# A change to a kernel

A Trainium2 kernel in raw Bass. Each change is traced through the code before it is run; then its result is given, and at the end why.

## The inputs

From the reference program:

~~~python
kernel_name = 'mk_decoder_preln_d4_seqx_r8_9bbc5f'
~~~

The reference program's inputs, by name, type and shape:

~~~text
x: float32 [8, 128, 128]
ctx_2048: float32 [8, 120, 256]
mask_BxS2_if0: int32 [8, 120]
mask_BxS2_ik0: int32 [8, 120]
L0_attn_W_Q: float32 [128, 128]
L0_attn_W_K: float32 [128, 128]
L0_attn_W_V: float32 [128, 128]
L0_attn_W_O: float32 [128, 128]
L0_xattn_W_in: float32 [128, 128]
L0_xattn_b_in: float32 [128]
L0_xattn_g_res: float32 [128]
L0_xattn_g_init: float32 [256]
L0_ffn_gate_w: float32 [128, 8]
L0_ffn_gate_b: float32 [8]
L0_ffn_w1: float32 [8, 128, 512]
L0_ffn_b1: float32 [8, 512]
L0_ffn_w2: float32 [8, 512, 128]
L0_ffn_b2: float32 [8, 128]
L1_attn_ln1_g: float32 [128]
L1_attn_ln1_b: float32 [128]
L1_attn_ln2_g: float32 [128]
L1_attn_ln2_b: float32 [128]
L1_attn_W1: float32 [128, 512]
L1_attn_b1: float32 [512]
L1_attn_W2: float32 [512, 128]
L1_attn_b2: float32 [128]
L1_xattn_b: float32 [1]
L1_ffn_router_w: float32 [8, 128]
L1_ffn_router_b: float32 [8]
L1_ffn_lang_w: float32 [4, 128]
L1_ffn_lang_b: float32 [4]
L1_ffn_w1: float32 [8, 128, 512]
L1_ffn_b1: float32 [8, 512]
L1_ffn_w2: float32 [8, 512, 128]
L1_ffn_b2: float32 [8, 128]
L2_attn_W_in: float32 [128, 512]
L2_attn_conv_w: float32 [4, 256, 256]
L2_attn_conv_b: float32 [256]
L2_attn_W_x: float32 [256, 96]
L2_attn_W_dt: float32 [64, 256]
L2_attn_b_dt: float32 [256]
L2_attn_A_log: float32 [256, 16]
L2_attn_D: float32 [256]
L2_attn_W_out: float32 [256, 128]
L2_xattn_Wq: float32 [128, 1024]
L2_xattn_Wkv: float32 [256, 2048]
L2_xattn_null_kv: float32 [2, 64]
L2_xattn_Wout: float32 [1024, 128]
L2_xattn_ln_scale: float32 [128]
L2_xattn_ln_bias: float32 [128]
L2_ffn_shared_w1: float32 [256, 128]
L2_ffn_shared_w2: float32 [128, 256]
L2_ffn_expert_w1: float32 [8, 256, 128]
L2_ffn_expert_w2: float32 [8, 128, 256]
L2_ffn_router_w: float32 [8, 128]
L2_ffn_ln_gamma: float32 [128]
L2_ffn_ln_beta: float32 [128]
L3_attn_w_qkv: float32 [128, 384]
L3_attn_w_out: float32 [128, 128]
L3_xattn_W_in: float32 [128, 128]
L3_xattn_b_in: float32 [128]
L3_xattn_g_res: float32 [128]
L3_xattn_g_init: float32 [256]
L3_ffn_Wg: float32 [128, 8]
L3_ffn_bg: float32 [8]
L3_ffn_W1: float32 [8, 128, 512]
L3_ffn_b1: float32 [8, 512]
L3_ffn_W2: float32 [8, 512, 128]
L3_ffn_b2: float32 [8, 128]
~~~

## The kernel

This version passes the check below. Parts that the changes do not touch are left out, as marked.

~~~python
from contextlib import ExitStack
import numpy as np
import concourse.bass as bass
from concourse import mybir
F32 = mybir.dt.float32
BF16 = mybir.dt.bfloat16
I32 = mybir.dt.int32
U16 = mybir.dt.uint16
ACT = mybir.ActivationFunctionType
ALU = mybir.AluOpType
AX = mybir.AxisListType
P = 128
B, S, D = 8, 128, 128
TOK = B * S
M, CTX = 120, 256
LN_EPS = 1e-5
HALF = 512
DEPOOL_EPS = 0.001
NEG = -1e30
PT0, OB, MB = 4, 6, 7
class Signal:
    def __init__(self, sem):
        self.sem, self.total = sem, 0
    def take(self, count):
        base = self.total
        self.total += count
        return Share(self.sem, base)
class Share:
    def __init__(self, sem, base):
        self.sem, self.base = sem, base
    def upto(self, n):
        return self.sem, n + self.base
class Chain:
    def __init__(self, eng, sem):
        self.eng, self.sem, self.base, self.n = eng, sem, 0, 0
        self.i, self.per = None, 0
    def step(self, ins):
        ins.then_inc(self.sem, 1)
        self.n += 1
    def settle(self):
        if self.i is None:
            if self.base + self.n:
                self.eng.wait_ge(self.sem, self.base + self.n)
        else:
            self.eng.wait_ge(self.sem, self.i * self.per + (self.base + self.n))
    def link(self, ins):
        self.step(ins)
        self.settle()
    def enter(self, i, per):
        self.base, self.n, self.i, self.per = self.base + self.n, 0, i, per
# ... lines 51 to 56 stand in the diff
    shape[axis] = n
    return new.to_broadcast(shape)
class Norm:
    def __init__(self, k, src=None, again=False, eps=LN_EPS):
        self.k, self.src, self.again, self.eps = k, k.x if src is None else src, again, eps
        self.var_ready = k.sig["var_ready"].take(1)
        self.rstd_ready = k.sig["rstd_ready"].take(1)
        self.xn_ready = k.sig["xn_ready"].take(B)
    def vector(self, dve):
        k = self.k
        k.dchain.settle()
        dve.tensor_scalar(k.var_eps[:, :], k.mv[:, :, 1], self.eps, None, ALU.add).then_inc(self.var_ready.sem, 1)
        dve.wait_ge(*self.rstd_ready.upto(1))
        for b in range(B):
            dve.tensor_scalar(k.xn[:, b, :], self.src[:, b, :], k.mv[:, b, 0:1], k.rstd[:, b:b + 1],
                              ALU.subtract, ALU.mult).then_inc(self.xn_ready.sem, 1)
# ... lines 73 to 85 left out
def token_stats(k, dve, src, bs):
    for b in bs:
        k.dchain.step(dve.bn_stats(k.bn[:, b, :], src[:, b, :]))
    k.dchain.settle()
    for b in bs:
        k.dchain.step(dve.bn_aggr(k.mv[:, b, :], k.bn[:, b, :]))
class Turn:
    def __init__(self, k, norm):
        self.k, self.norm = k, norm
        self.turned = k.sig["x_turned"].take(2)
        self.xT_ready = k.sig["xnT_ready"].take(2)
# ... lines 97 to 103 left out
    def scalar(self, act, scale=1.0, bias=0.0):
        k = self.k
        for h in range(2):
            act.wait_ge(*self.turned.upto(h + 1))
            act.activation(k.xnT[:, h * HALF:(h + 1) * HALF], k.ps[:, PT0 + h, :], ACT.Identity,
                           scale=scale, bias=bias).then_inc(self.xT_ready.sem, 1)
class Attention:
    UNITS = 4
    def __init__(self, k, norm, turn, kind):
        self.k, self.norm, self.turn, self.kind = k, norm, turn, kind
        self.H = 8 if kind == "context" else 16
        self.dh = D // self.H
        self.per = self.H // self.UNITS
# ... lines 117 to 381 stand in the diff
        self.nf = 2 if kind == "bit" else 4
        self.func = {"gelu": ACT.Gelu, "bit": ACT.Silu}.get(kind, ACT.Relu)
        self.routed = kind != "dense"
        self.b2 = kind in ("relu", "gelu", "gate")
        self.first = {"dense": -2, "bit": 2}.get(kind, 0)
        self.items = {"dense": 2, "bit": 18}.get(kind, 16)
        sig = k.sig
# ... lines 389 to 394 left out
        if kind in ("relu", "gelu", "gate"):
# ... lines 396 to 407 left out
        if kind in ("gelu", "gate", "bit"):
# ... lines 409 to 499 left out
        if self.kind in ("gelu", "gate", "bit"):
# ... lines 501 to 562 left out
    def add(self, dve, i, p, acc):
        k = self.k
        for h in range(2):
# ... lines 566 to 568 left out
            if p == "shared" or self.kind == "dense":
                ins = dve.tensor_tensor(acc[:, 4 * h:4 * h + 4, :], acc[:, 4 * h:4 * h + 4, :],
                                        k.ps[:, 4 + h, :].rearrange("s (b d) -> s b d", d=D), ALU.add)
            else:
                for j in range(4):
                    t = 4 * h + j
                    ins = dve.scalar_tensor_tensor(acc[:, t, :], k.ps[:, 4 + h, j * P:(j + 1) * P],
# ... lines 576 to 616 left out
        last = dve.tensor_reduce(k.rank[:, :, :], k.more[:, :, :, :], AX.X, ALU.add)
# ... lines 618 to 637 left out
        self.k, self.norm, self.turn, self.w_inT, self.pooled, self.nth = k, norm, turn, w_inT, pooled, nth
        self.pooled_in = k.sig["dp_pooled_in"].take(1)
        self.y_done = k.sig["dp_y_done"].take(2)
# ... lines 641 to 653 left out
    def vector(self, dve):
        k = self.k
        dve.wait_ge(*self.pooled_in.upto(1))
        for h in range(2):
            dve.wait_ge(*self.y_done.upto(h + 1))
            k.dchain.link(dve.tensor_tensor(k.x[:, 4 * h:4 * h + 4, :], k.x[:, 4 * h:4 * h + 4, :],
                                            k.ps[:, h, :].rearrange("s (b d) -> s b d", d=D), ALU.add))
            token_stats(k, dve, k.x, range(4 * h, 4 * h + 4))
class AfterNorm:
    def __init__(self, k, norm, gain, bias):
        self.k, self.norm, self.gain, self.bias = k, norm, gain, bias
# ... lines 665 to 668 left out
    def vector(self, dve):
        k, c = self.k, self.k.dchain
        dve.wait_ge(*self.norm.xn_ready.upto(B))
        dve.wait_ge(*self.bias_in.upto(1))
        for h in range(2):
            q = slice(4 * h, 4 * h + 4)
            c.link(dve.tensor_tensor(k.xn[:, q, :], k.xn[:, q, :], bcast(self.gain, 1, 4), ALU.mult))
            c.link(dve.tensor_tensor(k.x[:, q, :], k.x[:, q, :], k.xn[:, q, :], ALU.add))
            token_stats(k, dve, k.x, range(4 * h, 4 * h + 4))
class DenseStart:
    def __init__(self, k, norm):
        self.k, self.norm = k, norm
        self.ready = k.sig["dense_start"].take(1)
# ... lines 682 to 687 left out
    def vector(self, dve):
        dve.wait_ge(*self.ready.upto(1))
# ... lines 690 to 692 left out
        self.k, self.norm, self.turn = k, norm, turn
        sig = k.sig
# ... lines 695 to 718 left out
        self.y_done = [t(f"y_done{c}", self.N) for c in range(2)]
# ... lines 720 to 740 left out
        for out, w, rows, sig in ((4, k.mb_wx[:, :, 0:64], 64, self.dl_done), (6, k.wx3[:, :, :], 96, self.bc_done)):
# ... lines 742 to 752 left out
        for bank in range(4, 8):
# ... lines 754 to 835 left out
        src = k.ps[:, 6:8, :].rearrange("p a n -> p (a n)")
# ... lines 837 to 908 left out
class WideCross:
    H, DH, T = 16, 64, M + 1
    def __init__(self, k, norm, turn):
        self.k, self.norm, self.turn = k, norm, turn
        sig = k.sig
# ... lines 914 to 918 left out
        self.q_ready = sig["at_kv_ready"].take(B)
        self.k_ready = sig["wc_k_ready"].take(B)
        self.v_ready = sig["at_v_ready"].take(B)
        self.s_done = sig["at_s_done"].take(4 * B)
        self.max_ready = sig["at_max_ready"].take(4 * B)
        self.p_ready = sig["at_p_ready"].take(4 * B)
        self.pt_done = sig["at_pt_done"].take(4 * B)
        self.ptv_ready = sig["at_ptv_ready"].take(2 * B)
        self.pta_ready = sig["at_pta_ready"].take(2 * B)
        self.av_done = sig["wc_av_done"].take(4 * B)
        self.o_ready = sig["wc_o_ready"].take(4 * B)
        self.oT_done = sig["wc_oT_done"].take(2 * B)
        self.oT_ready = sig["wc_oT_ready"].take(2 * B)
        self.y_done = sig["at_y_done"].take(B)
# ... lines 933 to 975 left out
    def project(self, pe, i, p):
# ... lines 977 to 999 left out
    def scores(self, pe, i, p, u):
        k = self.k
        b = 2 * i + p
        if u == 0:
            pe.wait_ge(*self.q_ready.upto(2 * i + 2))
            pe.wait_ge(*self.k_ready.upto(2 * i + 2))
            pe.wait_ge(*self.v_ready.upto(2 * i + 2))
        if p:
            pe.wait_ge(*self.p_ready.upto(8 * i + u + 1))
        r = slice(64 * (u % 2), 64 * (u % 2) + 64)
        for j in range(4):
            c = 4 * (u // 2) + j
            m = pe.matmul(k.ps[:, u, j * P:j * P + self.T], k.qT[p][r, c, :], k.kT[p][r, c, :], start=True, stop=True)
        m.then_inc(self.s_done.sem, 1)
    def values(self, pe, i, p):
        k = self.k
        b = 2 * i + p
        def turn(u):
            pe.wait_ge(*self.p_ready.upto(4 * b + u + 1))
            ready = self.pta_ready if u % 2 else self.ptv_ready
            pe.wait_ge(*ready.upto(2 * b + u // 2))
            for j in range(4):
                t = pe.transpose(k.ps[0:self.T, PT0 + u % 2, j * P:(j + 1) * P], k.p[p][:, 4 * u + j, 0:self.T], k.ident)
            t.then_inc(self.pt_done.sem, 1)
        def times_v(u):
            ready = self.pta_ready if u % 2 else self.ptv_ready
            pe.wait_ge(*ready.upto(2 * b + u // 2 + 1))
            pe.wait_ge(*self.o_ready.upto(4 * b + u))
            w = self.DH + 1
            for j in range(4):
                h = 2 * (4 * (u // 2) + j) + u % 2
                m = pe.matmul(k.ps[:, OB, j * w:(j + 1) * w], k.pT[u % 2][0:self.T, j, :],
                              k.wv[p][0:self.T, h * w:(h + 1) * w], start=True, stop=True)
            m.then_inc(self.av_done.sem, 1)
# ... lines 1034 to 1043 left out
    def turn_out(self, pe, i, p, half):
        k = self.k
        b = 2 * i + p
        pe.wait_ge(*self.o_ready.upto(4 * b + 2 * half + 2))
        pe.wait_ge(*self.oT_ready.upto(2 * b + half))
        for j in range(4):
            t = pe.transpose(k.ps[:, MB, j * P:(j + 1) * P], k.wo_in[:, (4 * half + j) * P:(4 * half + j + 1) * P], k.ident)
        t.then_inc(self.oT_done.sem, 1)
    def out(self, pe, i, p):
        k = self.k
        b = 2 * i + p
        pe.wait_ge(*self.oT_ready.upto(2 * b + 2))
        pe.wait_ge(*self.y_ready.upto(b))
        pe.wait_ge(*self.o_ready.upto(4 * b + 4))
        for c in range(8):
            m = pe.matmul(k.ps[:, OB, 3 * P:4 * P], k.woT[:, c, :], k.wout[:, c, :], start=c == 0, stop=c == 7)
        m.then_inc(self.y_done.sem, 1)
    def vector(self, dve):
        k, c = self.k, self.k.dchain
        with dve.Fori(0, B // 2) as i:
# ... lines 1064 to 1071 left out
            for p in range(2):
                b = 2 * i + p
                for u in range(4):
                    dve.wait_ge(*self.s_done.upto(4 * b + u + 1))
                    hs = slice(4 * u, 4 * u + 4)
                    src = k.ps[:, u, :].rearrange("q (h t) -> q h t", t=P)[:, :, 0:self.T]
# ... lines 1078 to 1092 left out
    def turned(self, dve, b, u):
        k = self.k
        dve.wait_ge(*self.pt_done.upto(4 * b + u + 1))
        dve.wait_ge(*self.av_done.upto(4 * b + max(u - 1, 0)))
        dve.tensor_copy(k.pT[0][0:self.T, :, :].rearrange("t h q -> t (h q)"), k.ps[0:self.T, PT0, :])\
            .then_inc(self.ptv_ready.sem, 1)
    def outputs(self, dve, b, u):
        k, c = self.k, self.k.dchain
        w = self.DH + 1
# ... lines 1102 to 1110 stand in the diff
        k = self.k
        dve.wait_ge(*self.y_done.upto(b + 1))
        dve.tensor_copy(k.r[:, b, :], k.ps[:, OB, 3 * P:4 * P]).then_inc(self.y_ready.sem, 1)
    def scalar(self, act):
# ... lines 1115 to 1117 left out
        with act.Fori(0, B // 2) as i:
            for p in range(2):
                b = 2 * i + p
                act.wait_ge(*self.k_done.upto(b + 1))
                act.wait_ge(*self.s_done.upto(8 * i))
# ... lines 1123 to 1154 left out
    def turned_out(self, act, b, half):
        k = self.k
        act.wait_ge(*self.oT_done.upto(2 * b + half + 1))
        act.wait_ge(*self.y_done.upto(b))
        act.activation(k.woT[:, 4 * half:4 * half + 4, :].rearrange("p c t -> p (c t)"), k.ps[:, MB, :], ACT.Copy)\
            .then_inc(self.oT_ready.sem, 1)
# ... lines 1161 to 1168 left out
def constants():
# ... lines 1170 to 1183 left out
    causal = np.where(off >= 0, 0.0, NEG)
    band = np.where(np.abs(off) <= 32, 0.0, NEG)
# ... lines 1186 to 1190 left out
class Setup:
# ... lines 1192 to 1257 left out
    def vector_first(self, dve):
# ... lines 1259 to 1266 left out
        for j in range(2):
            src = k.wT[:, j, :].rearrange("p (h j) -> p h j", j=8)
# ... lines 1269 to 1338 left out
    def scalar_second(self, act):
        k = self.k
        for j in range(4):
            act.wait_ge(*self.ctx_turned.upto(j + 1))
            src = k.ps[:, j % 2, :].rearrange("p (b c t) -> p c b t", b=2, c=2)[:, :, :, 0:M]
            dst = k.ctxT[:, :, 2 * j * M:2 * (j + 1) * M].rearrange("p c (b t) -> p c b t", t=M)
# ... lines 1345 to 1371 left out
class BitWeights:
# ... lines 1373 to 1379 left out
    def vector(self, dve):
        k, c = self.k, self.k.dchain
        k.arrived(dve, "bit")
        for j, (raw, n, width) in enumerate(((k.bit_raw1, 18, P), (k.bit_raw2, 9, 2 * P))):
            sc = k.bit_scale[:, 18 * j:18 * j + n]
            c.link(dve.tensor_reduce(sc, raw[:, :, :], AX.X, ALU.add, apply_absolute_value=True))
            c.link(dve.tensor_scalar(sc, sc, 1.0 / width, 1e-5, ALU.mult, ALU.max))
        c.step(dve.tensor_scalar(k.bit_half[:, :], k.bit_scale[:, :], 0.5, None, ALU.mult))
        dve.tensor_scalar(k.bit_mhalf[:, :], k.bit_scale[:, :], -0.5, None, ALU.mult).then_inc(self.scale_ready.sem, 1)
    def pool(self, pool):
        k, c = self.k, self.k.pchain
        pool.wait_ge(*self.scale_ready.upto(1))
        for j, (raw, n, width) in enumerate(((k.bit_raw1, 18, P), (k.bit_raw2, 9, 2 * P))):
            for t in range(n):
# ... lines 1394 to 1398 left out
                last = pool.tensor_tensor(raw[:, t, :], k.bit_up[:, 0:width], k.bit_down[:, 0:width], ALU.subtract)
# ... lines 1400 to 1421 left out
class Arena:
    def __init__(self, tensor):
        self.tensor, self.at, self.most = tensor, 0, 0
    def take(self, *shape, dtype=F32):
# ... lines 1426 to 1435 left out
        elif len(shape) == 3:
            v = v.rearrange("p (a b c) -> p a b c", a=shape[0], b=shape[1])
        return v
    def rewind(self, at):
        self.at = at
# ... lines 1441 to 1447 stand in the diff
ff_l_ready ff_e_ready dp_pooled_in dp_y_done an_bias_in dense_start
mb_in_done mb_u_in mb_gate_ready mb_conv_done mb_u_ready mb_dl_done mb_dl_ready mb_bc_done mb_bc_ready mb_dt_done
mb_z_ready mb_lg_ready mb_du_ready mb_a_exp mb_started mb_pad_ready mb_b_done mb_c_done mb_c_ready mb_dA_ready0 mb_dA_ready1
mb_dbu_done mb_scanned0 mb_scanned1 mb_sc_ready0 mb_sc_ready1 mb_y_done0 mb_y_done1 mb_yg_ready mb_out_done
wc_q_done wc_k_done wc_k_ready wc_av_done wc_o_ready wc_oT_done wc_oT_ready
su_w_turned su_w_ready su_flipped su_small_turned su_small_ready su_idx_ready su_idx_turned su_idxT_ready
su_edges_ready su_count_done su_edge_ready su_plug_done su_plug_ready su_pick_ready su_pick_turned su_pickT_ready
# ... lines 1455 to 1461 stand in the diff
    "vector": {"ff_acc_done": 1, "at_kv_ready": 1, "at_ptv_ready": 1, "at_o_ready": 1, "at_res_done": 1,
# ... lines 1463 to 1469 stand in the diff
    with ctx:
        k = Kit()
        k.sig = {n: Signal(ctx.enter_context(nc.semaphore(n))) for n in SIGNALS}
        k.loads = {n: ctx.enter_context(nc.semaphore("ld_" + n)) for n in LOADS}
        k.ring_loaded = [Signal(ctx.enter_context(nc.semaphore(f"ring_loaded{p}"))) for p in range(2)]
        k.ring_copied = [Signal(ctx.enter_context(nc.semaphore(f"ring_copied{p}"))) for p in range(2)]
        preset = ctx.enter_context(nc.semaphore("preset"))
        stored = ctx.enter_context(nc.semaphore("stored"))
        chains = [ctx.enter_context(nc.semaphore(n)) for n in ("vector_chain", "scalar_chain", "pool_chain")]
# ... lines 1479 to 1482 left out
        keep = Arena(ctx.enter_context(nc.sbuf_tensor("keep", [P, KEEP_WORDS], F32)))
        work = Arena(ctx.enter_context(nc.sbuf_tensor("work", [P, WORK_WORDS], F32)))
        k.ps = ctx.enter_context(nc.psum_tensor("banks", [P, 8, HALF], F32))
        early = keep.take(3 * P + 6)
        k.ident, k.cosT, k.sinT = (early[:, j * P:(j + 1) * P] for j in range(3))
        k.head_of4, k.head_of2 = early[:, 3 * P:3 * P + 4], early[:, 3 * P + 4:3 * P + 6]
# ... lines 1489 to 1491 left out
        k.ident16, k.causal, k.band = (halves[:, j * P:(j + 1) * P] for j in range(3))
        k.sel = halves[0:96, 3 * P:35 * P]
        k.x, k.xn, k.r = (keep.take(B, D) for _ in range(3))
        k.xnT = keep.take(TOK)
        k.mv, k.bn = keep.take(B, 2), keep.take(B, 6)
        k.var_eps, k.rstd, k.root1, k.root2, k.ms = (keep.take(B) for _ in range(5))
        k.minus_half, k.ones = keep.take(1), keep.take(P)
# ... lines 1499 to 1510 left out
        k.l0_qk = [k.wT[:, 0, :], k.w_flip[:, 0, :], k.wT[:, 1, :], k.w_flip[:, 1, :]]
        k.l0_wvT, k.l0_woT = k.wT[:, 2, :], k.wT[:, 3, :]
        l3_qkv, k.l3_wo = keep.take(3 * D), keep.take(D)
        k.l3_qk, k.l3_wv = [l3_qkv[:, 0:D], l3_qkv[:, D:2 * D]], l3_qkv[:, 2 * D:3 * D]
        blocks = keep.take(3, TOK)
        k.b2_blocks = {n: blocks[0:64, j, :] for j, n in enumerate(("relu", "gelu", "gate"))}
        k.ctx, k.ctxT = keep.take(B * CTX), keep.take(2, B * M)
        k.pooled_raw = keep.take(B, D)
        k.key_row, k.key_b, k.null_k = keep.take(B * M), keep.take(1), keep.take(1)
# ... lines 1520 to 1530 left out
        at = keep.at
        k.bit_raw1, k.bit_raw2 = keep.take(18, P), keep.take(9, 2 * P)
        keep.rewind(at)
        k.wq, k.wkv, k.wout = keep.take(8 * P), keep.take(2, 2048), keep.take(8, D)
# ... lines 1535 to 1562 stand in the diff
        k.wv = [work.take(16 * 65) for _ in range(2)]
        k.cT = [work.take(2, M) for _ in range(2)]
        k.wo_in, k.woT = work.take(1024), work.take(8, P)
        work.rewind(0)
        k.gate, k.u = work.take(2, TOK), work.take(2, TOK)
        k.delta, k.du, k_sC = work.take(2, TOK), work.take(2, TOK), work.take(2, TOK)
        at = work.at
# ... lines 1570 to 1588 left out
        t1 = Turn(k, n1)
        l0_cross = Depool(k, n1, t1, k.wT[:, 4, :], k.pooled0, 1)
        n2 = Norm(k)
        t2 = Turn(k, n2)
        l0_ffn = Experts(k, n2, t2, "relu")
        n3 = Norm(k)
        t3 = Turn(k, n3)
        l1_attn = Attention(k, n3, t3, "self")
        n4 = Norm(k, src=k.r)
        t4 = Turn(k, n4)
# ... lines 1599 to 1634 left out
        def _(sp):
# ... lines 1636 to 1712 left out
        def _(pe):
# ... lines 1714 to 1874 left out
~~~

## The check

Each version is built for the chip and then run in the instruction-level simulator with its race detector on. The run must end, and the outputs must be finite and agree with the reference within bounds. A version can fail by a data race, a semaphore race, a deadlock, NaN or inf, wrong values, a read of memory that it has not written, or a refusal by the build. The simulator fills memory that was never written with NaN and refuses most reads of bytes that still belong to an earlier tile. The race detector takes semaphore waits and drains, with what follows from them, as order. Queue order serves between TensorE's matmuls and transposes, except in the row-tile case below; on another engine it does not order a compute instruction's write after an earlier compute instruction's read, whatever the distance. It also counts as data races, when nothing orders them, two engines on one PSUM bank and 32-partition quadrant, reads included; two matmuls from different row tiles of one tiling mode into one bank and quadrant; and two Pool instructions in which different Q7 cores both read or both write the same 16 partitions, the cores being counted from each operand's start partition. A wait on an engine's compute instruction covers its earlier compute instructions. Most reads of SBUF or PSUM bytes last written under another tensor's name are refused, padding included.

## Change 1, to the kernel above

~~~diff
--- before.py
+++ after.py
@@ -51,6 +51,8 @@
     def leave(self, trips):
         assert self.n == self.per, (self.n, self.per)
         self.base, self.n, self.i = self.base + trips * self.per, 0, None
+def strided(flat, n, step, width):
+    return bass.AP(tensor=flat.tensor, offset=flat.offset, ap=[flat.ap[0], [step, n], [1, width]])
 def bcast(ap, axis, n):
     new = ap.unsqueeze(axis)
     shape = list(new.shape)
@@ -117,265 +119,308 @@
         self.T = M if kind == "context" else S
         self.scale = 1.0 / np.sqrt(8.0) if kind in ("rope", "packed") else 1.0
         self.proj = kind in ("rope", "packed")
-        self.v = k.v8 if kind == "context" else k.v16
+        self.v = k.ctx.rearrange("t (b n) -> t b n", b=B)[:, :, P:CTX] if kind == "context" else k.v_tok if self.proj else k.xn
+        self.q_all = k.q_all if self.proj else k.xnT
+        self.k_all = k.k_all if self.proj else k.ctxT[:, 0, :] if kind == "context" else k.xnT
         sig = k.sig
-        self.v_clear = sig["at_v_clear"].take(1)
-        self.xT_ready = sig["at_xT_ready"].take(B)
+        self.vb_ready = sig["at_vb_ready"].take(B)
         self.kv_ready = sig["at_kv_ready"].take(B)
-        self.v_ready = sig["at_v_ready"].take(B)
         self.s_done = sig["at_s_done"].take(4 * B)
         self.max_ready = sig["at_max_ready"].take(4 * B)
         self.p_ready = sig["at_p_ready"].take(4 * B)
+        self.rec_ready = sig["at_rec_ready"].take(4 * B)
+        self.pn_ready = sig["at_pn_ready"].take(4 * B)
         self.pt_done = sig["at_pt_done"].take(4 * B)
         self.ptv_ready = sig["at_ptv_ready"].take(2 * B)
         self.pta_ready = sig["at_pta_ready"].take(2 * B)
         self.av_even = sig["at_av_even"].take(2 * B)
         self.av_odd = sig["at_av_odd"].take(2 * B)
-        self.o_ready = sig["at_o_ready"].take(B)
+        self.oT_ready = sig["at_oT_ready"].take(B)
+        self.y_done = sig["at_y_done"].take(B)
+        self.res_done = sig["at_res_done"].take(B)
         if self.proj:
-            self.qkv_done = sig["at_qkv_done"].take(B)
-            self.oT_done = sig["at_oT_done"].take(B)
-            self.oT_ready = sig["at_oT_ready"].take(B)
-            self.y_done = sig["at_y_done"].take(B)
-            self.res_done = sig["at_res_done"].take(B)
+            self.v_ready = sig["at_v_ready"].take(2)
+            self.vp_done = sig["at_vp_done"].take(2)
+            self.qk_done = sig["at_qk_done"].take(8 if kind == "rope" else 4)
+            self.turned_qk = sig["at_turned_qk"].take(4)
+            self.q_ready = sig["at_q_ready"].take(2)
+    def each(self, eng, step):
+        step(0, 0)
+        with eng.Fori(0, B // 2 - 1) as i:
+            step(i, 1)
+            step(i + 1, 0)
+        step(B // 2 - 1, 1)
+    def place(self, i, p):
+        fixed = isinstance(i, int)
+        return fixed and p == 0, fixed and p == 1, (i, 1) if p == 0 else (i + 1, 0)
     def tensor(self, pe):
-        k = self.k
-        with pe.Fori(0, B // 2) as i:
-            if self.proj:
-                for p in range(2):
-                    self.project(pe, i, p)
-            self.scores(pe, i, 0, range(4))
-            self.values(pe, i, 0)
-            self.scores(pe, i, 1, range(2))
-            if self.proj:
-                self.turn_out(pe, i, 0)
-            self.scores(pe, i, 1, range(2, 4))
-            self.values(pe, i, 1)
-            if self.proj:
-                self.turn_out(pe, i, 1)
-                self.out(pe, i, 1)
-    def project(self, pe, i, p):
+        if self.proj:
+            self.project(pe)
+        for u in range(4):
+            self.scores(pe, 0, 0, u)
+        def sequence(i, p):
+            first, last, nxt = self.place(i, p)
+            for u in range(4):
+                if not last:
+                    self.scores(pe, *nxt, u)
+                self.turn_weights(pe, i, p, u)
+                if u:
+                    self.times_v(pe, i, p, u - 1)
+                if u == 0 and not first:
+                    self.out(pe, i, p)
+            self.times_v(pe, i, p, 3)
+        self.each(pe, sequence)
+        self.out(pe, B // 2, 0)
+    def project(self, pe):
+        k = self.k
+        pe.wait_ge(*self.turn.xT_ready.upto(2))
+        wv = k.l0_wvT if self.kind == "rope" else k.l3_wv
+        for b in range(B):
+            m = pe.matmul(k.ps[:, 6 + b // 4, b % 4 * P:(b % 4 + 1) * P], k.xnT[:, b * P:(b + 1) * P], wv,
+                          start=True, stop=True)
+            if b % 4 == 3:
+                m.then_inc(self.vp_done.sem, 1)
+        weights = k.l0_qk if self.kind == "rope" else k.l3_qk
+        for h in range(2):
+            for j, w in enumerate(weights):
+                bank = len(weights) * h + j
+                if bank >= 6:
+                    pe.wait_ge(*self.v_ready.upto(bank - 5))
+                pe.matmul(k.ps[:, bank, :], w, k.xnT[:, h * HALF:(h + 1) * HALF], start=True, stop=True)\
+                    .then_inc(self.qk_done.sem, 1)
+        pe.wait_ge(*self.turned_qk.upto(4))
+        if self.kind == "packed":
+            pe.wait_ge(*self.q_ready.upto(2))
+    def scores(self, pe, i, p, u):
         k = self.k
         b = 2 * i + p
-        pe.wait_ge(*self.xT_ready.upto(b + 1))
-        pe.wait_ge(*self.p_ready.upto(8 * i))
-        for j, w in enumerate(k.l0_qk if self.kind == "rope" else k.l3_qk):
-            pe.matmul(k.ps[:, 2 * p, j * P:(j + 1) * P], w, k.xT[p][:, :], start=True, stop=True)
-        wv = k.l0_wvT if self.kind == "rope" else k.l3_wv
-        pe.matmul(k.ps[:, 2 * p + 1, 0:P], k.xT[p][:, :], wv, start=True, stop=True).then_inc(self.qkv_done.sem, 1)
-    def scores(self, pe, i, p, units):
+        if u == 0:
+            pe.wait_ge(*self.kv_ready.upto(b + 1))
+        pe.wait_ge(*self.p_ready.upto(0 if isinstance(b, int) and b == 0 else 8 * i + (4 * p + u - 3)))
+        out = k.ps[:, u, :].rearrange("q (h t) -> q h t", t=P)[:, 0:self.per, 0:self.T]
+        g = slice(32 * u, 32 * u + 32)
+        mask = self.kind != "packed"
+        if self.kind == "context":
+            pe.matmul(out, k.ones, bcast(k.key_row[:, bass.ts(b, M)], 1, self.per), start=True, stop=False)
+        elif mask:
+            pe.matmul(out, k.ident16, bcast(k.causal if self.kind == "rope" else k.band, 1, self.per),
+                      start=True, stop=False)
+        pe.matmul(out, k.q[p][g, :], k.kb[p][g, 0:self.per, 0:self.T], start=not mask, stop=True)\
+            .then_inc(self.s_done.sem, 1)
+    def turn_weights(self, pe, i, p, u):
         k = self.k
         b = 2 * i + p
-        q = k.q[p] if self.proj else k.xT[p]
-        for u in units:
-            need = b + 1 if p or u < 2 or not self.proj else 2 * i + 2
-            pe.wait_ge(*self.kv_ready.upto(need))
-            if self.proj:
-                pe.wait_ge(*self.v_ready.upto(need))
-            if p:
-                pe.wait_ge(*self.p_ready.upto(8 * i + u + 1))
-            else:
-                pe.wait_ge(*self.p_ready.upto(8 * i))
-            out = k.ps[:, u, :].rearrange("q (h t) -> q h t", t=P)[:, 0:self.per, 0:self.T]
-            g = slice(32 * u, 32 * u + 32)
-            mask = self.kind != "packed"
-            if self.kind == "context":
-                pe.matmul(out, k.ones, bcast(k.key_row[:, bass.ts(b, M)], 1, self.per), start=True, stop=False)
-            elif mask:
-                pe.matmul(out, k.ident16, bcast(k.causal if self.kind == "rope" else k.band, 1, self.per),
-                          start=True, stop=False)
-            pe.matmul(out, q[g, :], k.kb[p][g, 0:self.per, 0:self.T], start=not mask, stop=True)\
-                .then_inc(self.s_done.sem, 1)
-    def values(self, pe, i, p):
+        pe.wait_ge(*self.pn_ready.upto(4 * b + u + 1))
+        ready = self.pta_ready if u % 2 else self.ptv_ready
+        pe.wait_ge(*ready.upto(2 * b + u // 2))
+        for j in range(self.per):
+            t = pe.transpose(k.ps[0:self.T, PT0 + u % 2, j * P:(j + 1) * P],
+                             k.p[p][:, u * self.per + j, 0:self.T], k.ident)
+        t.then_inc(self.pt_done.sem, 1)
+    def times_v(self, pe, i, p, u):
         k = self.k
         b = 2 * i + p
-        def turn(u):
-            pe.wait_ge(*self.p_ready.upto(4 * b + u + 1))
-            ready = self.pta_ready if u % 2 else self.ptv_ready
-            pe.wait_ge(*ready.upto(2 * b + u // 2))
-            for j in range(self.per):
-                t = pe.transpose(k.ps[0:self.T, PT0 + u % 2, j * P:(j + 1) * P],
-                                 k.p[p][:, u * self.per + j, 0:self.T], k.ident)
-            t.then_inc(self.pt_done.sem, 1)
-        def times_v(u):
+        if u == 0:
+            pe.wait_ge(*self.oT_ready.upto(b))
+            pe.wait_ge(*self.vb_ready.upto(b + 1))
+        ready = self.pta_ready if u % 2 else self.ptv_ready
+        pe.wait_ge(*ready.upto(2 * b + u // 2 + 1))
+        for j in range(self.per):
+            h = u * self.per + j
+            m = pe.matmul(k.ps[:, OB, 0:P], k.v_block[p][0:self.T, h, :], k.pT[u % 2][0:self.T, j, :],
+                          start=h == 0, stop=h == self.H - 1)
+        m.then_inc((self.av_odd if u % 2 else self.av_even).sem, 1)
+    def out(self, pe, i, p):
+        k = self.k
+        b = 2 * i + p
+        pe.wait_ge(*self.oT_ready.upto(b))
+        pe.wait_ge(*self.res_done.upto(b - 1))
+        if self.proj:
+            y = pe.matmul(k.ps[:, MB, 0:P], k.oT, k.l0_woT if self.kind == "rope" else k.l3_wo, start=True, stop=True)
+        else:
+            y = pe.transpose(k.ps[:, MB, 0:P], k.oT, k.ident)
+        y.then_inc(self.y_done.sem, 1)
+    def vector(self, dve):
+        k, c = self.k, self.k.dchain
+        if self.proj:
+            self.keys(dve)
+        for u in range(4):
+            self.maxima(dve, 0, 0, u)
+            if u:
+                self.sums(dve, 0, 0, u - 1)
+        self.sequence_vector(dve, 0, 0)
+        with dve.Fori(0, B // 2 - 1) as i:
+            c.enter(i, 2 * (4 + 4))
+            self.sequence_vector(dve, i, 1)
+            self.sequence_vector(dve, i + 1, 0)
+        c.leave(B // 2 - 1)
+        self.sequence_vector(dve, B // 2 - 1, 1)
+        self.residual(dve, B // 2, 0)
+        dve.wait_ge(*self.res_done.upto(B))
+        token_stats(k, dve, k.r if self.kind == "self" else k.x, range(B))
+    def sequence_vector(self, dve, i, p):
+        first, last, nxt = self.place(i, p)
+        for u in range(4):
+            if not last:
+                self.maxima(dve, *nxt, u)
             if u == 0:
-                pe.wait_ge(*self.o_ready.upto(b))
-                pe.wait_ge(*self.v_ready.upto(b + 1))
-            ready = self.pta_ready if u % 2 else self.ptv_ready
-            pe.wait_ge(*ready.upto(2 * b + u // 2 + 1))
-            w = self.dh + 1
-            for j in range(self.per):
-                h = u * self.per + j
-                m = pe.matmul(k.ps[:, OB, h * w:(h + 1) * w], k.pT[u % 2][0:self.T, j, :],
-                              self.v[p][0:self.T, h * w:(h + 1) * w], start=True, stop=True)
-            m.then_inc((self.av_odd if u % 2 else self.av_even).sem, 1)
-        turn(0)
-        turn(1)
-        if p and self.proj:
-            self.out(pe, i, 0)
-        times_v(0)
-        turn(2)
-        times_v(1)
-        turn(3)
-        times_v(2)
-        times_v(3)
-    def turn_out(self, pe, i, p):
-        k = self.k
-        b = 2 * i + p
-        pe.wait_ge(*self.o_ready.upto(b + 1))
-        pe.wait_ge(*self.oT_ready.upto(b))
-        pe.transpose(k.ps[:, MB, 2 * P:3 * P], k.o[:, :], k.ident).then_inc(self.oT_done.sem, 1)
-    def out(self, pe, i, p):
-        k = self.k
-        b = 2 * i + p
-        pe.wait_ge(*self.oT_ready.upto(b + 1))
-        pe.wait_ge(*self.res_done.upto(b))
-        pe.matmul(k.ps[:, MB, 3 * P:4 * P], k.oT[:, :], k.l0_woT if self.kind == "rope" else k.l3_wo,
-                  start=True, stop=True).then_inc(self.y_done.sem, 1)
-    def vector(self, dve):
-        k = self.k
-        c = k.dchain
-        per = 2 * ({"rope": 6, "packed": 1}.get(self.kind, 0) + 4 + (1 if self.proj else 2))
-        with dve.Fori(0, B // 2) as i:
-            c.enter(i, per)
-            for p in range(2):
-                self.keys(dve, i, p)
-            for p in range(2):
-                b = 2 * i + p
-                for u in range(4):
-                    self.maxima(dve, b, p, u)
-                if p and self.proj:
-                    self.residual(dve, 2 * i)
-                for u in (0, 2):
-                    dve.wait_ge(*self.pt_done.upto(4 * b + u + 1))
-                    dve.wait_ge(*self.av_even.upto(2 * b + u // 2))
-                    n = self.per * P
-                    dve.tensor_copy(k.pT[0][0:self.T, :, :].rearrange("t h q -> t (h q)")[:, 0:n],
-                                    k.ps[0:self.T, PT0, 0:n]).then_inc(self.ptv_ready.sem, 1)
-                self.outputs(dve, b)
-                if p and self.proj:
-                    self.residual(dve, b)
-        c.leave(B // 2)
-        if self.proj:
-            dve.wait_ge(*self.res_done.upto(B))
-        else:
-            c.settle()
-        token_stats(k, dve, k.r if self.kind == "self" else k.x, range(B))
-    def keys(self, dve, i, p):
+                self.sums(dve, i, p, 3)
+            elif not last:
+                self.sums(dve, *nxt, u - 1)
+            if u % 2 == 0:
+                self.turned_weights(dve, i, p, u)
+            if u == 1 and not first:
+                self.residual(dve, i, p)
+    def keys(self, dve):
+        k = self.k
+        if self.kind == "packed":
+            for h in range(2):
+                dve.wait_ge(*self.qk_done.upto(2 * h + 2))
+                dve.tensor_copy(k.k_all[:, h * HALF:(h + 1) * HALF], k.ps[:, 2 * h + 1, :])\
+                    .then_inc(self.turned_qk.sem, 2)
+            return
+        four = lambda v: v.rearrange("p (b t) -> p b t", t=S)
+        for h in range(2):
+            for j in range(2):
+                q = slice((2 * j) * HALF, (2 * j + 1) * HALF)
+                r = slice((2 * j + 1) * HALF, (2 * j + 2) * HALF)
+                dve.wait_ge(*self.qk_done.upto(4 * h + 2 * j + 2))
+                k.dchain.step(dve.tensor_tensor(four(k.terms[h][:, q]), four(k.ps[:, 4 * h + 2 * j, :]),
+                                                bcast(k.cosT, 1, 4), ALU.mult))
+                dve.tensor_tensor(four(k.terms[h][:, r]), four(k.ps[:, 4 * h + 2 * j + 1, :]),
+                                  bcast(k.sinT, 1, 4), ALU.mult).then_inc(self.turned_qk.sem, 1)
+    def maxima(self, dve, i, p, u):
         k, c = self.k, self.k.dchain
-        b = 2 * i + p
-        if self.proj:
-            dve.wait_ge(*self.qkv_done.upto(b + 1))
-            dve.wait_ge(*self.s_done.upto(8 * i))
-            slot = lambda j: k.ps[:, 2 * p, j * P:(j + 1) * P]
-        if self.kind == "rope":
-            c.step(dve.tensor_tensor(k.t1[p][:, :], slot(0), k.cosT, ALU.mult))
-            c.step(dve.tensor_tensor(k.t2[p][:, :], slot(1), k.sinT, ALU.mult))
-            c.step(dve.tensor_tensor(k.t3[p][:, :], slot(2), k.cosT, ALU.mult))
-            c.link(dve.tensor_tensor(k.t4[p][:, :], slot(3), k.sinT, ALU.mult))
-            c.step(dve.tensor_tensor(k.q[p][:, :], k.t1[p][:, :], k.t2[p][:, :], ALU.add))
-            c.link(dve.tensor_tensor(k.t3[p][:, :], k.t3[p][:, :], k.t4[p][:, :], ALU.add))
-            keys = k.t3[p][:, :]
-        elif self.kind == "packed":
-            c.step(dve.tensor_copy(k.q[p][:, :], slot(0)))
-            keys = slot(1)
-        else:
-            dve.wait_ge(*self.xT_ready.upto(b + 1))
-            dve.wait_ge(*self.s_done.upto(8 * i))
-            keys = k.xT[p][:, :] if self.kind == "self" else k.ctxT[:, 0, bass.ts(b, M)]
-        hm = k.head_of4 if self.per == 4 else k.head_of2
-        dve.tensor_tensor(k.kb[p][:, 0:self.per, 0:self.T], bcast(keys, 1, self.per), bcast(hm, 2, self.T),
-                          ALU.mult).then_inc(self.kv_ready.sem, 1)
-    def maxima(self, dve, b, p, u):
-        k, c = self.k, self.k.dchain
-        dve.wait_ge(*self.s_done.upto(4 * b + u + 1))
+        dve.wait_ge(*self.s_done.upto(4 * (2 * i + p) + u + 1))
         hs = slice(u * self.per, (u + 1) * self.per)
         src = k.ps[:, u, :].rearrange("q (h t) -> q h t", t=P)[:, 0:self.per, 0:self.T]
         c.link(dve.tensor_reduce(k.mx[p][:, hs], src, AX.X, ALU.max))
         dve.tensor_scalar(k.nmx[p][:, hs], k.mx[p][:, hs], -self.scale, None, ALU.mult)\
             .then_inc(self.max_ready.sem, 1)
-    def outputs(self, dve, b):
+    def turned_weights(self, dve, i, p, u):
+        k = self.k
+        b = 2 * i + p
+        dve.wait_ge(*self.pt_done.upto(4 * b + u + 1))
+        dve.wait_ge(*self.av_even.upto(2 * b + u // 2))
+        n = self.per * P
+        dve.tensor_copy(k.pT[0][0:self.T, :, :].rearrange("t h q -> t (h q)")[:, 0:n],
+                        k.ps[0:self.T, PT0, 0:n]).then_inc(self.ptv_ready.sem, 1)
+    def sums(self, dve, i, p, u):
         k, c = self.k, self.k.dchain
-        w = self.dh + 1
-        dve.wait_ge(*self.av_odd.upto(2 * b + 2))
-        O = k.ps[:, OB, 0:self.H * w].rearrange("q (h w) -> q h w", w=w)
-        c.link(dve.reciprocal(k.rec[:, 0:self.H], O[:, :, self.dh]))
-        if self.proj:
-            dve.wait_ge(*self.oT_done.upto(b))
-        dve.tensor_tensor(k.o[:, :].rearrange("q (h w) -> q h w", w=self.dh), O[:, :, 0:self.dh],
-                          bcast(k.rec[:, 0:self.H], 2, self.dh), ALU.mult).then_inc(self.o_ready.sem, 1)
-        if not self.proj:
-            dve.wait_ge(*self.o_ready.upto(b + 1))
-            base, dst = (k.xn, k.r) if self.kind == "self" else (k.x, k.x)
-            c.step(dve.tensor_tensor(dst[:, b, :], base[:, b, :], k.o[:, :], ALU.add))
-    def residual(self, dve, b):
-        k, c = self.k, self.k.dchain
-        dve.wait_ge(*self.y_done.upto(b + 1))
-        dve.tensor_tensor(k.x[:, b, :], k.x[:, b, :], k.ps[:, MB, 3 * P:4 * P], ALU.add)\
-            .then_inc(self.res_done.sem, 1)
+        dve.wait_ge(*self.p_ready.upto(4 * (2 * i + p) + u + 1))
+        hs = slice(u * self.per, (u + 1) * self.per)
+        c.link(dve.tensor_reduce(k.total[p][:, hs], k.p[p][:, hs, 0:self.T], AX.X, ALU.add))
+        dve.reciprocal(k.rec[p][:, hs], k.total[p][:, hs]).then_inc(self.rec_ready.sem, 1)
+    def residual(self, dve, i, p):
+        k = self.k
+        b = 2 * i + p
+        base, dst = (k.xn, k.r) if self.kind == "self" else (k.x, k.x)
+        dve.wait_ge(*self.y_done.upto(b))
+        dve.tensor_tensor(dst[:, b - 1, :], base[:, b - 1, :], k.ps[:, MB, 0:P], ALU.add).then_inc(self.res_done.sem, 1)
     def pool(self, pool):
-        k = self.k
+        k, c = self.k, self.k.pchain
         pool.wait_ge(*self.turn.xT_ready.upto(1))
         for p in range(2):
-            t = pool.memset(self.v[p], 1.0)
-        t.then_inc(self.v_clear.sem, 1)
+            c.step(pool.memset(k.v_block[p][:, 0:self.H, :], 0.0))
         pool.wait_ge(*self.turn.xT_ready.upto(2))
-        with pool.Fori(0, B // 2) as i:
-            for p in range(2):
-                b = 2 * i + p
-                if self.proj:
-                    pool.wait_ge(*self.qkv_done.upto(2 * i))
-                else:
-                    pool.wait_ge(*self.s_done.upto(8 * i))
-                    pool.wait_ge(*self.kv_ready.upto(2 * i))
-                pool.tensor_copy(k.xT[p][:, :], k.xnT[:, bass.ts(b, P)]).then_inc(self.xT_ready.sem, 1)
+        if self.kind == "rope":
+            for h in range(2):
+                for j, dst in enumerate((k.q_all, k.k_all)):
+                    pool.wait_ge(*self.turned_qk.upto(2 * h + j + 1))
+                    c.step(pool.tensor_tensor(dst[:, h * HALF:(h + 1) * HALF],
+                                              k.terms[h][:, 2 * j * HALF:(2 * j + 1) * HALF],
+                                              k.terms[h][:, (2 * j + 1) * HALF:(2 * j + 2) * HALF], ALU.add))
+        elif self.kind == "packed":
+            pool.wait_ge(*self.turned_qk.upto(4))
+            pool.wait_ge(*self.q_ready.upto(2))
+        c.settle()
+        self.keys_of(pool, 0, 0)
+        if self.proj:
+            pool.wait_ge(*self.v_ready.upto(2))
+        self.values_of(pool, 0, 0)
+        def sequence(i, p):
+            first, last, nxt = self.place(i, p)
+            if not last:
+                self.keys_of(pool, *nxt)
+            for u in range(4):
+                self.normalise(pool, i, p, u)
+            if not last:
+                self.values_of(pool, *nxt)
+        self.each(pool, sequence)
+    def keys_of(self, pool, i, p):
+        k = self.k
+        b = 2 * i + p
+        hm = k.head_of4 if self.per == 4 else k.head_of2
+        pool.wait_ge(*self.s_done.upto(0 if isinstance(b, int) and b == 0 else 8 * i + (4 * p - 4)))
+        pool.tensor_copy(k.q[p], self.q_all[:, bass.ts(b, P)])
+        pool.tensor_tensor(k.kb[p][:, 0:self.per, 0:self.T], bcast(self.k_all[:, bass.ts(b, self.T)], 1, self.per),
+                           bcast(hm, 2, self.T), ALU.mult).then_inc(self.kv_ready.sem, 1)
+    def values_of(self, pool, i, p):
+        k = self.k
+        b = 2 * i + p
+        pool.wait_ge(*self.av_odd.upto(0 if isinstance(b, int) and b == 0 else 4 * i + (2 * p - 2)))
+        flat = k.v_block[p].rearrange("t h f -> t (h f)")
+        dst = strided(flat[0:self.T, :], self.H, P + self.dh, self.dh)
+        src = self.v[0:self.T, bass.ds(b, 1), :].rearrange("t o (h d) -> t (o h) d", d=self.dh)
+        pool.tensor_copy(dst, src).then_inc(self.vb_ready.sem, 1)
+    def normalise(self, pool, i, p, u):
+        k = self.k
+        pool.wait_ge(*self.rec_ready.upto(4 * (2 * i + p) + u + 1))
+        hs = slice(u * self.per, (u + 1) * self.per)
+        w = k.p[p][:, hs, 0:self.T]
+        pool.tensor_tensor(w, w, bcast(k.rec[p][:, hs], 2, self.T), ALU.mult).then_inc(self.pn_ready.sem, 1)
     def scalar(self, act):
-        k = self.k
-        with act.Fori(0, B // 2) as i:
-            for p in range(2):
-                b = 2 * i + p
-                if self.proj:
-                    act.wait_ge(*self.qkv_done.upto(b + 1))
-                    src = k.ps[:, 2 * p + 1, 0:P]
-                elif self.kind == "self":
-                    act.wait_ge(*self.norm.xn_ready.upto(b + 1))
-                    src = k.xn[:, b, :]
-                else:
-                    src = k.ctx[:, bass.ts(b, CTX)][0:M, P:CTX]
-                act.wait_ge(*self.av_odd.upto(4 * i))
-                act.wait_ge(*self.v_clear.upto(1))
-                w = self.dh + 1
-                dst = self.v[p][0:self.T, 0:self.H * w].rearrange("t (h w) -> t h w", w=w)[:, :, 0:self.dh]
-                act.activation(dst, src.rearrange("t (h w) -> t h w", w=self.dh), ACT.Copy)\
-                    .then_inc(self.v_ready.sem, 1)
-            for p in range(2):
-                b = 2 * i + p
-                for u in range(4):
-                    self.weights(act, i, b, p, u)
-                    if p and u == 1 and self.proj:
-                        self.turned_out(act, 2 * i)
-                for u in (1, 3):
-                    act.wait_ge(*self.pt_done.upto(4 * b + u + 1))
-                    act.wait_ge(*self.av_odd.upto(2 * b + u // 2))
-                    n = self.per * P
-                    act.activation(k.pT[1][0:self.T, :, :].rearrange("t h q -> t (h q)")[:, 0:n],
-                                   k.ps[0:self.T, PT0 + 1, 0:n], ACT.Copy).then_inc(self.pta_ready.sem, 1)
-                if p and self.proj:
-                    self.turned_out(act, b)
-    def weights(self, act, i, b, p, u):
-        k = self.k
+        if self.proj:
+            self.values(act)
+        if self.kind == "packed":
+            self.queries(act)
+        for u in range(4):
+            self.weights(act, 0, 0, u)
+        def sequence(i, p):
+            first, last, nxt = self.place(i, p)
+            for u in range(4):
+                if u % 2:
+                    self.turned_weights_odd(act, i, p, u)
+                if not last:
+                    self.weights(act, *nxt, u)
+            self.outputs(act, i, p)
+        self.each(act, sequence)
+    def values(self, act):
+        k = self.k
+        for h in range(2):
+            act.wait_ge(*self.vp_done.upto(h + 1))
+            act.activation(k.v_tok[:, 4 * h:4 * h + 4, :], k.ps[:, 6 + h, :].rearrange("t (b n) -> t b n", b=4), ACT.Copy)\
+                .then_inc(self.v_ready.sem, 1)
+    def queries(self, act):
+        k = self.k
+        for h in range(2):
+            act.wait_ge(*self.qk_done.upto(2 * h + 1))
+            act.activation(k.q_all[:, h * HALF:(h + 1) * HALF], k.ps[:, 2 * h, :], ACT.Copy).then_inc(self.q_ready.sem, 1)
+    def weights(self, act, i, p, u):
+        k = self.k
+        b = 2 * i + p
         act.wait_ge(*self.max_ready.upto(4 * b + u + 1))
-        act.wait_ge(*self.pt_done.upto(8 * i))
+        if u == 0:
+            act.wait_ge(*self.pt_done.upto(0 if isinstance(b, int) and b == 0 else 8 * i + (4 * p - 4)))
         for j in range(self.per):
             h = u * self.per + j
             e = act.activation(k.p[p][:, h, 0:self.T], k.ps[:, u, j * P:j * P + self.T], ACT.Exp,
                                bias=k.nmx[p][:, h:h + 1], scale=float(self.scale))
         e.then_inc(self.p_ready.sem, 1)
-    def turned_out(self, act, b):
-        k = self.k
-        act.wait_ge(*self.oT_done.upto(b + 1))
+    def turned_weights_odd(self, act, i, p, u):
+        k = self.k
+        b = 2 * i + p
+        act.wait_ge(*self.pt_done.upto(4 * b + u + 1))
+        act.wait_ge(*self.av_odd.upto(2 * b + u // 2))
+        n = self.per * P
+        act.activation(k.pT[1][0:self.T, :, :].rearrange("t h q -> t (h q)")[:, 0:n],
+                       k.ps[0:self.T, PT0 + 1, 0:n], ACT.Copy).then_inc(self.pta_ready.sem, 1)
+    def outputs(self, act, i, p):
+        k = self.k
+        b = 2 * i + p
+        act.wait_ge(*self.av_odd.upto(2 * b + 2))
         act.wait_ge(*self.y_done.upto(b))
-        act.activation(k.oT[:, :], k.ps[:, MB, 2 * P:3 * P], ACT.Copy).then_inc(self.oT_ready.sem, 1)
+        act.activation(k.oT, k.ps[:, OB, 0:P], ACT.Copy).then_inc(self.oT_ready.sem, 1)
 class Experts:
     def __init__(self, k, norm, turn, kind):
         self.k, self.norm, self.turn, self.kind = k, norm, turn, kind
@@ -1102,9 +1147,9 @@
         dve.wait_ge(*self.av_done.upto(4 * b + u + 1))
         dve.wait_ge(*self.oT_done.upto(2 * b))
         O = k.ps[:, OB, 0:4 * w].rearrange("q (h w) -> q h w", w=w)
-        c.link(dve.reciprocal(k.rec[:, 0:4], O[:, :, self.DH]))
+        c.link(dve.reciprocal(k.rec[0][:, 0:4], O[:, :, self.DH]))
         dst = k.wo_in[:, :].rearrange("q (c r d) -> q c r d", r=2, d=self.DH)[:, 4 * (u // 2):4 * (u // 2) + 4, u % 2, :]
-        dve.tensor_tensor(dst, O[:, :, 0:self.DH], bcast(k.rec[:, 0:4], 2, self.DH), ALU.mult)\
+        dve.tensor_tensor(dst, O[:, :, 0:self.DH], bcast(k.rec[0][:, 0:4], 2, self.DH), ALU.mult)\
             .then_inc(self.o_ready.sem, 1)
         dve.wait_ge(*self.o_ready.upto(4 * b + u + 1))
     def collect(self, dve, b):
@@ -1441,7 +1486,7 @@
 class Kit:
     def arrived(self, eng, group):
         eng.wait_ge(self.loads[group], 16 * LOADS[group])
-SIGNALS = """result at_v_clear wc_clear var_ready rstd_ready xn_ready x_turned xnT_ready
+SIGNALS = """at_vb_ready at_rec_ready at_pn_ready at_vp_done at_qk_done at_turned_qk at_q_ready result at_v_clear wc_clear var_ready rstd_ready xn_ready x_turned xnT_ready
 at_xT_ready at_kv_ready at_v_ready at_s_done at_max_ready at_p_ready at_pt_done at_ptv_ready at_pta_ready
 at_av_even at_av_odd at_o_ready at_qkv_done at_oT_done at_oT_ready at_y_done at_res_done
 ff_h_done ff_h_ready ff_o_done ff_acc_done ff_router_done ff_w_ready ff_w_turned ff_wT_ready ff_b2_done
@@ -1455,7 +1500,7 @@
 su_ctx_turned su_ctxT_ready su_ms_ready su_ctxn_ready su_spread_done su_spread_ready su_pooled_done su_pooled_in
 su_keyrow su_pooled_ready bw_scale_ready bw_rounded bw_turned bw_in_sbuf""".split()
 CREDITS = {
-    "tensor": {"ff_o_done": 2, "at_s_done": 1, "at_pt_done": 1, "at_av_even": 1, "at_av_odd": 1, "at_qkv_done": 1,
+    "tensor": {"ff_o_done": 2, "at_s_done": 1, "at_pt_done": 5, "at_av_even": 1, "at_av_odd": 1, "at_qkv_done": 1,
                "at_oT_done": 1, "at_y_done": 1, "mb_y_done0": 1, "mb_y_done1": 1, "wc_av_done": 1, "wc_oT_done": 1},
     "scalar": {"ff_h_ready": 4, "at_v_ready": 1, "at_p_ready": 1, "at_pta_ready": 1, "at_oT_ready": 1, "mb_c_ready": 1,
                "wc_k_ready": 1, "wc_oT_ready": 1},
@@ -1463,7 +1508,7 @@
                "mb_dbu_done": 1, "mb_scanned0": 1, "mb_scanned1": 1, "wc_o_ready": 1},
     "pool": {"mb_sc_ready0": 1, "mb_sc_ready1": 1},
 }
-KEEP_WORDS, WORK_WORDS = 38300, 14880
+KEEP_WORDS, WORK_WORDS = 38000, 15200
 PRESETS = 6
 def decoder(nc, a, out):
     ctx = ExitStack()
@@ -1535,28 +1580,29 @@
         k.p = [work.take(16, P) for _ in range(2)]
         k.pT = [work.take(4, P) for _ in range(2)]
         k.mx, k.nmx = ([work.take(16) for _ in range(2)] for _ in range(2))
-        k.rec = work.take(16)
+        k.total, k.rec = ([work.take(16) for _ in range(2)] for _ in range(2))
         at = work.at
-        k.xT, k.q, k.t1, k.t2, k.t3, k.t4 = ([work.take(P) for _ in range(2)] for _ in range(6))
+        k.terms = [v.rearrange("p h t -> p (h t)") for v in k.p]
+        k.q = [work.take(P) for _ in range(2)]
+        k.q_all, k.k_all, k.v_tok = work.take(TOK), work.take(TOK), work.take(B, D)
         k.kb = [work.take(4, P) for _ in range(2)]
-        k.o, k.oT = work.take(P), work.take(P)
-        k.v16 = [work.take(16 * 9) for _ in range(2)]
-        k.v8 = [work.take(8 * 17) for _ in range(2)]
-        after_attention = work.at
-        k.hT = [work.take(4, HALF) for _ in range(2)]
-        work.rewind(after_attention)
-        k.w_raw = work.take(6, P)
+        k.oT = work.take(P)
         late = work.take(3 * P)
         k.upto_here, k.iota, k.filter = (late[:, j * P:(j + 1) * P] for j in range(3))
-        k.lens, k.cum, k.idx = (work.take(M)[0:B, :] for _ in range(3))
-        k.lens_i = work.take(M)[0:B, :].bitcast(I32)
-        k.key_mask = work.take(B * M)[0:1, :].bitcast(I32)
         k.idxT, k.edge, k.plug = work.take(B), work.take(B), work.take(B)
         k.ctx_mv, k.ctx_ms = work.take(B, 2), work.take(B)
-        k.edges, k.pick = work.take(B, S), work.take(B, M)
-        k.pickT, k.patches = (v.rearrange("p h t -> p (h t)")[:, 0:TOK] for v in k.p)
-        k.ctx_n = work.take(B, D)
+        k.w_raw = k.terms[0][:, TOK:TOK + 6 * P].rearrange("p (a b) -> p a b", a=6)
+        k.edges = k.terms[1][:, TOK:2 * TOK].rearrange("p (b t) -> p b t", b=B)
+        k.pickT, k.patches = (v[:, 0:TOK] for v in k.terms)
+        k.lens, k.cum, k.idx, lens = (k.k_all[0:B, j * M:(j + 1) * M] for j in range(4))
+        k.lens_i, k.key_mask = lens.bitcast(I32), k.q_all[0:1, 0:B * M].bitcast(I32)
+        k.pick = k.pooled_raw.rearrange("p b t -> p (b t)")[:, 0:B * M].rearrange("p (b t) -> p b t", b=B)
+        k.ctx_n = k.r
         k.pooled0, k.pooled3 = k.edges, k.pooled_raw
+        after_attention = work.at
+        k.v_block = [work.take(16, P) for _ in range(2)]
+        work.rewind(after_attention)
+        k.hT = [work.take(4, HALF) for _ in range(2)]
         work.rewind(at)
         k.qT = [work.take(8, P) for _ in range(2)]
         k.kT = [work.take(8, M + 1) for _ in range(2)]
~~~

### Trace

1. Diff in order.
- New `strided` builds an AP by hand.
- `Attention` is rewritten: project all tokens first (banks 0-7), scores one sequence ahead (banks 0-3), `sums` on VectorE, `normalise` on Pool, block-diagonal `v_block` accumulated in OB, `out` into MB columns 0:P.
- `WideCross` uses `k.rec[0]`.
- Seven signals are added, and the `at_pt_done` credit goes from 1 to 5.
- KEEP is 38000 and WORK 15200.
- The work arena is re-laid: `terms` over `k.p`, setup buffers over `terms`, `k_all`, `q_all`, `pooled_raw` and `k.r`, and `v_block` sharing space with `hT`.

2. `strided`: is the destination legal? `ap=[flat.ap[0], [step, n], [1, width]]` keeps dim 0 as the partition step. With H=16, dh=8 the last element is 15*136+7 = 2047 of 2048; with H=8, dh=16 it is 7*144+15 = 1023. Block h starts at h*P+h*dh, which is the diagonal. The operand stays inside its row, as the Trainium skill's SBUF page demands of later dims.

3. Loop coverage. `each` runs b=0, then trips i=0..2 with b=2i+1 and 2i+2, then b=7. `place` gives the next b: (0,1) after 0, (1,0) after (0,1), and (3,1) after (3,0). No sequence is skipped. `out` and `residual` act on b-1: first 0, and `(B//2, 0)` gives 7.

4. Chain count. `c.enter(i, 2 * (4 + 4))`: each sequence makes four `maxima` links and four `sums` links (unit 3 of this sequence, 0-2 of the next). Two sequences make 16, and the `leave` assertion holds. Three trips match `leave(B // 2 - 1)`.

5. Scores against old readers. The wait is 8i+4p+u-3 = 4(b-1)+u+1, so unit u of b-1 has been exponentiated before bank u is rewritten. `maxima` of that unit precedes through `max_ready`. At b=1, u=0 that is 1; at b=7, u=3 it is 28. No bank conflict there.

6. `keys_of` writes `k.q[p]` and `kb[p]` after `s_done` 4b-4, which is all of b-2. At b=1 the value is 0 and at b=2 it is 4. `values_of` waits `av_odd` 2b-2, the last odd product of b-2, and the final `times_v(3)` is odd, so every reader of `v_block[p]` is covered. The memsets are settled by `c.settle()`.

7. Can `p[p]` be overwritten while Pool or VectorE still reads it? `weights` at u=0 waits `pt_done` 4b-4. Those transposes waited `pn_ready`, which waited `rec_ready`, which followed the reduce. The same path orders `total` and `rec` two sequences later. `normalise` works in place on its own operand.

8. Output path. PE rewrites OB at u=0 after `oT_ready` b; ACT rewrites `oT` after `y_done` b; PE rewrites MB after `res_done` b-1; `residual` waits `y_done` b. Only head 0 has `start=True`, and each matmul covers all 128 output partitions, so the accumulation bits suit the Trainium skill's PSUM page. The interleaved transposes use banks 4 and 5.

9. Deadlock, middle trip b: PE asks for scores (b+1, 0), whose keys Pool makes before `normalise(b, 0)`. That needs `sums(b, 0)`, done by VectorE in sequence b-1 at u=1. `sums(b, 3)` comes after `maxima(b+1, 0)`, whose scores PE issues before the turn. ACT's odd copy at u=1 precedes `weights(b+1, 1)`, and PE's turn 1 needs only `pn_ready` and older copies. At b=7, `last` drops all next-sequence work. No cycle appears.

10. Projection. Rope uses banks 0-7; banks 6 and 7 wait `v_ready` 1 and 2, and `turned_qk` reaches 4. Packed uses banks 0-3 for its queries and keys, and its two increments of 2 also reach 4. Is `.then_inc(self.turned_qk.sem, 2)` legal? The Trainium skill's overview gives compute semaphores increments of 1, while the printed lines do not show a builder check on this count. Its only waits are for the full 4, so the arithmetic holds; the legality stays a risk.

11. `self.v[0:self.T, bass.ds(b, 1), :].rearrange("t o (h d) -> t (o h) d")` merges a size-1 dim. For context the o step is 256 while H*dh is 128. The address is right for count 1; how the builder treats that merge is not visible.

12. Space in bytes. Arenas: (38000+15200)*4 = 212,800 against about 208 KiB, so it just fits. Work: 5248 up to `at`, then 256+3072+1024+128 = 9728, late and small buffers 10160, `v_block` or `hT` 14256. WideCross reaches about 13840. Mamba's remainder and the full keep total are not printed.

13. Aliases. `k.pooled0` is `edges`, now in `terms[1]`, hence in `k.p[1]`, which attention overwrites. `l0_cross` is given it. Does Setup write it before or after the layer-0 attention? `pickT` and `patches` already lay over `k.p`, so that part of Setup was separate from attention, but the order and the writer of `pooled0` are in left-out lines. `pick` over `pooled_raw` and `lens` over `k_all` rest on the same lines. No fault can be shown from what is printed.

14. Shared signal `at_kv_ready` now rises on Pool here and elsewhere for `q_ready` in WideCross. Bases from `take` keep the layers apart, and the layers are joined by data. The changed `pt_done` credit shifts only that base.

15. Weighing: the new pipeline's counts and reuse waits close. The riskiest access is `weights` rewriting `k.p`, closed by `pt_done` 4b-4 inside attention; against Setup's aliases it is closed only by unseen order. The increment of 2 and the rearrange are smaller risks. The forecast is a pass, with wrong values through an alias as the main alternative.

Verdict before the run: it passes the check (chance of passing: 66 in 100).

### Result

The version deadlocked.

~~~text
DeadlockException: Deadlock detected!
simulate(): machine quiescent with 17 timeline(s) still parked — deadlock:
  core 0 I-2784: parked on SemWait { wait: SyncWait { sync_type: semaphore, id: 106, ant_name: Some("at_q_ready"), wait_mode: sem_ge_imm, wait_value: Some(4), wait_reg: None }, receive_overhead_ns: 12 }
  core 0 I-5568: parked on SemWait { wait: SyncWait { sync_type: semaphore, id: 118, ant_name: Some("at_s_done"), wait_mode: sem_ge_imm, wait_value: Some(130), wait_reg: None }, receive_overhead_ns: 7 }
  core 0 I-7513: parked on SemWait { wait: SyncWait { sync_type: semaphore, id: 119, ant_name: Some("at_max_ready"), wait_mode: sem_ge_imm, wait_value: Some(129), wait_reg: None }, receive_overhead_ns: 4 }
[cut]
~~~

## Trying a fix

The first parked wait asks `at_q_ready` for 4. Two attentions have `self.proj`, the `rope` and the `packed` one, and each executes `self.q_ready = sig["at_q_ready"].take(2)`. Only `queries` raises the signal, twice, and `scalar` calls it for `packed` alone. The `rope` layer thus reserves two counts that nothing supplies, so `upto(2)` in `packed` means 2 + 2 = 4 while the semaphore stops at 2. TensorE and Pool both have that wait; the message does not name the parked one. Without scores, the waits on `at_s_done` 130 and `at_max_ready` 129 follow; the rest is cut. The added reservation line set this off. The reservation must equal the increments of each kind. Mending it there avoids dummy increments in `rope`. The other new reservations match their printed increments.

~~~diff
--- before.py
+++ after.py
@@ -144,5 +144,5 @@
             self.qk_done = sig["at_qk_done"].take(8 if kind == "rope" else 4)
             self.turned_qk = sig["at_turned_qk"].take(4)
-            self.q_ready = sig["at_q_ready"].take(2)
+            self.q_ready = sig["at_q_ready"].take(2 if self.kind == "packed" else 0)
     def each(self, eng, step):
         step(0, 0)
~~~

With no reservation by `rope`, `packed` starts at base 0, waits for 2 and receives 2 from `queries`. The wait still covers both copies into `q_all`, so no ordering is lost, and no space changes. The earlier attentions completed, and `packed` shares their pipeline. The remaining risk is a fault in the tail that the deadlock hid, such as an alias of `pooled_raw` or wrong final values. A pass is more likely. Chance of passing: 82 in 100.

The patched version passed the check.

The pass confirms that the reservation was the fault and that no second one stood behind it in this check; the patched version was not run on a chip. The patch cures the fault: `packed` still waits for both of its copies into `q_all`, with no order added, and no overlap or part of the change is given up. The aliases that the forecast feared, whose order rests on left-out lines, did not fail the check.

## Why change 1 failed

The rule comes from the code. `Signal.take` advances `total` by the declared count and the next share starts there, so an instance that adds less to the semaphore than it declared leaves it short of the counts that the later shares assume. Before the change no printed line of `Attention` took or waited on this signal. A chip would hang too: the Trainium skill's page on debugging hangs lists an unsatisfiable semaphore wait as a cause.

The trace in hindsight. Step 14 says "Bases from `take` keep the layers apart". That holds only if every taken count is also produced, which was assumed. Step 10 tested the project stage by recounting `turned_qk` and `v_ready`, but passed over `q_ready`, the one signal there that both kinds take but only one kind increments. The lines to compare were the `take(2)` inside `if self.proj` and the `if self.kind == "packed"` guarding `queries`. By contrast `qk_done` was declared as `8 if kind == "rope" else 4`.

The sentence "Its only waits are for the full 4" in step 10 holds for `packed`, where the increments of 2 are. It does not describe `rope`, in which Pool waits for `2 * h + j + 1`, 1 to 4 in turn, and the increments are of 1.

Step 9 found "No cycle appears", which does not cover a wait whose increments never come. Step 15 then says that "the new pipeline's counts and reuse waits close", which is false: the count of `q_ready` does not close.

The increment of 2 raised in step 10, the rearrange in step 11 and the aliases in step 13 are all still in the patched version, so none fails this check. The space sums of step 12 recount correctly, but its work figures from 5248 to 14256 and 13840 are words, not the bytes its opening names.

To carry over. Where instances of different kinds reserve counts on one cumulative semaphore, compare for each kind the number taken with the increments that kind really issues; a kind that takes more than it gives can leave a later instance's wait unreachable, and one that gives more than it takes can let a later wait pass too early.
